# A change to a kernel

A Trainium2 kernel in raw Bass. Each change is traced through the code before it is run; then its result is given, and at the end why.

## The inputs

From the reference program:

~~~python
kernel_name = 'mk_flamingo_gated_d2_seqx_r4_679b9d'
~~~

The reference program's inputs, by name, type and shape:

~~~text
x: float32 [4, 1024, 256]
ctx_768: float32 [4, 77, 192]
g_xattn: float32 [2]
g_ffn: float32 [2]
L0_xattn_Wq: float32 [256, 256]
L0_xattn_bq: float32 [256]
L0_xattn_Wk: float32 [192, 256]
L0_xattn_bk: float32 [256]
L0_xattn_Wv: float32 [192, 256]
L0_xattn_bv: float32 [256]
L0_xattn_Wo: float32 [256, 256]
L0_xattn_bo: float32 [256]
L0_ffn_Wg: float32 [256, 8]
L0_ffn_W1: float32 [8, 256, 1024]
L0_ffn_b1: float32 [8, 1024]
L0_ffn_W2: float32 [8, 1024, 256]
L0_ffn_b2: float32 [8, 256]
L1_xattn_w_q: float32 [256, 1024]
L1_xattn_w_kv: float32 [192, 2048]
L1_xattn_w_out: float32 [1024, 256]
L1_xattn_b_out: float32 [256]
L1_ffn_W_in: float32 [256, 1024]
L1_ffn_b_in: float32 [1024]
L1_ffn_W_out: float32 [1024, 256]
L1_ffn_b_out: float32 [256]
~~~

## The kernel

This version passes the check below. Parts that the changes do not touch are left out, as marked.

~~~python
from contextlib import ExitStack
import concourse.bass as bass
from concourse import mybir
F32 = mybir.dt.float32
BF16 = mybir.dt.bfloat16
I32 = mybir.dt.int32
I16 = mybir.dt.int16
U32 = mybir.dt.uint32
ALU = mybir.AluOpType
ACT = mybir.ActivationFunctionType
AX = mybir.AxisListType.X
RMAX = bass.bass_isa.ReduceOp.max
P = 128
B, N, D = 4, 1024, 256
KEYS, DC = 77, 192
TILES = B * N // P
TPB = N // P
KD = D // P
HEADS = 16
ROWS = HEADS * KEYS
RCH = -(-ROWS // P)
CTX_K = [(0, P), (P, DC - P)]
REPS = 3
HPB = 6
SB = [(j * HPB, min(HEADS, (j + 1) * HPB)) for j in range(-(-HEADS // HPB))]
E, F, TOPK = 8, 1024, 2
# ... lines 27 to 34 stand in the diff
def wait(eng, sem, value):
    if isinstance(value, int) and value <= 0:
        return
    eng.wait_ge(sem, value)
def counted(eng, value):
    return value if isinstance(value, int) else eng.snap(eng.to_reg(value))
# ... lines 41 to 43 left out
    def sb(self, name, shape, dt=F32):
        return self.ctx.enter_context(self.nc.sbuf_tensor(f"{self.tag}_{name}", shape, dt))
# ... lines 46 to 68 left out
def prologue(nc, io, C):
    with ExitStack() as ctx:
# ... lines 71 to 102 left out
        def _(dve):
# ... lines 104 to 108 left out
            dve.wait_ge(copied, 2 * B)
# ... lines 110 to 115 left out
def attention(nc, C, x_in, x_out, w, gate_col, split, v_dram):
# ... lines 117 to 126 left out
    with ExitStack() as ctx:
# ... lines 128 to 162 left out
        ps_x, ps_q = ps_xq[:, 0:D], ps_xq[:, D:2 * D]
# ... lines 164 to 181 left out
        def has(T):
            return 0 <= T < TILES
# ... lines 184 to 236 left out
        def _(pool):
# ... lines 238 to 251 left out
            for g, mine in vgroups:
                at, part = blocks[mine[0]][0] * P - g * hpg * KEYS, vmask[:, mine[0]:mine[-1] + 1, :]
# ... lines 254 to 256 left out
            for g, mine in vgroups:
                at, part = blocks[mine[0]][0] * P - g * hpg * KEYS, vmask[:, mine[0]:mine[-1] + 1, :]
# ... lines 259 to 264 left out
            def slot(T, t, b):
# ... lines 266 to 268 left out
                if has(T):
# ... lines 270 to 273 left out
                    at, cols = T // 2, slice(u * 512, (u + 1) * 512)
# ... lines 275 to 289 left out
        def _(pe):
# ... lines 291 to 314 left out
            def slot(T, t, b):
# ... lines 316 to 356 left out
                if has(T - 2):
# ... lines 358 to 361 left out
                    for g in range(ng):
                        mine = [i for i, (c, gg) in enumerate(blocks) if gg == g]
# ... lines 364 to 380 left out
        def _(act):
# ... lines 382 to 396 left out
            def slot(T, t, b):
# ... lines 398 to 402 left out
                if has(T):
                    act.wait_ge(s["q_done"], T + 1)
                    wait(act, s["scores_done"], NSB * T)
                    for g in range(ng):
                        ins = act.activation(qT[:, g, :], ps_q[:, g * P:(g + 1) * P], ACT.Identity, bias=bq[:, g:g + 1])
# ... lines 408 to 420 left out
                if has(T - 2):
                    wait(act, s["pv_done"], T - 2)
                    for j in range(3):
                        act.wait_ge(s["turned_p"], 3 * (T - 2) + j + 1)
                        if j < 2:
                            ins = act.activation(pT[:, 4 * j:4 * j + 4, :].rearrange("p c t -> p (c t)"), ps_p[:, j, :],
                                                 ACT.Copy)
                        else:
                            last = ROWS - (RCH - 1) * P
                            act.activation(pT[:, RCH - 2, :], ps_p[:, 2, 0:P], ACT.Copy)
                            ins = act.activation(pT[0:last, RCH - 1, :], ps_p[0:last, 2, P:2 * P], ACT.Copy)
# ... lines 432 to 446 left out
        def _(dve):
# ... lines 448 to 460 left out
            def block_keys(b):
                wait(dve, s["scores_done"], NSB * TPB * (b - 1))
                if b:
                    dve.wait_ge(s["kT_done"], 1)
                    rows = kT[:, :, b, :]
                else:
                    dve.wait_ge(s["mask_step"], 5)
                    dve.wait_ge(s["k_proj"], 1)
                    rows = ps_p[:, 0, 0:ng * KEYS].rearrange("p (g k) -> p g k", g=ng)
                dve.tensor_tensor(kblk[:, b % 2, :, :].rearrange("p g (h k) -> p g h k", k=KEYS),
                                  rows.unsqueeze(2).broadcast_to((P, ng, hpg, KEYS)),
                                  kmask[:, :].unsqueeze(1).unsqueeze(3).broadcast_to((P, ng, hpg, KEYS)),
                                  ALU.mult).then_inc(s["k_done"], 1)
            def block_values(b):
# ... lines 475 to 478 left out
                for g, mine in vgroups:
                    i0, n, c0 = mine[0], len(mine), blocks[mine[0]][0]
                    ins = dve.tensor_tensor(vblk[:, b % 2, i0:i0 + n, :].rearrange("p i (h d) -> p i h d", d=dh),
                                            v_flat[:, b, c0:c0 + n, :].unsqueeze(2).broadcast_to((P, n, hpg, dh)),
                                            vmask[:, i0:i0 + n, :].unsqueeze(3).broadcast_to((P, n, hpg, dh)), ALU.mult)
                ins.then_inc(s["v_done"], 1)
            def sums(T, v):
                dve.wait_ge(s["exp_done"], T + 1)
                dve.tensor_reduce(ssum[:, :], z[:, T % NZ, :].rearrange("p (h k) -> p h k", k=KEYS), AX,
                                  ALU.add).then_inc(s["sum_done"], 1)
# ... lines 489 to 497 left out
            def slot(T, t, b):
# ... lines 499 to 511 left out
                if has(T - SKEW):
# ... lines 513 to 518 left out
                    dve.scalar_tensor_tensor(out=xo[:, v, :], in0=ps_o, scalar=C.gate[:, gate_col:gate_col + 1],
                                             in1=x[:, (t - SKEW) % RING, :], op0=ALU.mult,
                                             op1=ALU.add).then_inc(s["xo_done"], 1)
# ... lines 522 to 529 left out
                if has(T):
# ... lines 531 to 536 left out
                    for j, (h0, h1) in enumerate(SB):
                        dve.scalar_tensor_tensor(
# ... lines 539 to 541 left out
                            op0=ALU.max, op1=ALU.subtract).then_inc(s["z_done"], 1)
            run(dve, slot)
def routing(nc, C, x1_dram, xn_dram, wg, w, folded):
# ... lines 545 to 552 left out
    RING_H = PAIRS_H // 2
# ... lines 554 to 563 left out
    with ExitStack() as ctx:
# ... lines 565 to 572 left out
        vst = m.sb("vst", [P, 2, B, D])
        wg_sb = m.sb("wg", [P, KD, 32])
        stats = m.sb("stats", [P, CH, 6])
        mv = m.sb("mv", [P, TILES, 2])
        veps = m.sb("veps", [P, TILES])
        rstd = m.sb("rstd", [P, TILES])
        lT = m.sb("lT", [P, 2, P])
        lower = m.sb("lower", [P, P])
        iota_i = m.sb("iota_i", [P, P], I32)
        iota = m.sb("iota", [P, P])
        token_i = m.sb("token_i", [P, TILES], I32)
        token = m.sb("token", [P, TILES])
        rank_i = m.sb("rank_i", [P, E], I32)
        rank = m.sb("rank", [P, E])
# ... lines 587 to 600 stand in the diff
        big = [m.sb(f"big{i}", [P, TILES, E]) for i in range(2)]
        hot = m.sb("hot", [P, TOPK, TILES, E])
        both = m.sb("both", [P, TILES, E])
        run_n = [m.sb(f"run_n{i}", [P, E, TILES]) for i in range(2)]
        pad = m.sb("pad", [P, 4 * 2 * KD * P - 7 * TILES * E])
        with ExitStack() as early:
            x = Mem(nc, early, C.sems, "route").sb("x", [P, TILES, D])
# ... lines 608 to 614 stand in the diff
        ps_x = m.ps("ps_x", [P, 2, 512])
        ps_lT = m.ps("ps_lT", [P, 512])
        ps_l = m.ps("ps_l", [P, 512])
        ps_f = m.ps("ps_f", [P, NF, 512])
        ps_inv = ps_l[:, P:P + 2 * NSUB]
        ps_n = ps_x[:, 0, :].rearrange("p (a n) -> p a n", a=2)
# ... lines 621 to 625 left out
        C.rows_stored, C.row_chunks = xn_stored, NCH // 2
# ... lines 627 to 642 left out
        def _(sp):
# ... lines 644 to 679 left out
            sp.dma_start(wg_sb[:, :, 0:E], wg.rearrange("(k p) e -> p k e", p=P)).then_inc(s["wg_in"], 16)
# ... lines 681 to 714 left out
        def _(pool):
            pool.memset(lower[:, :], 1.0).then_inc(s["const_step"], 1)
            pool.iota(iota_i[:, :], pattern=[[1, P]], base=0, channel_multiplier=0).then_inc(s["const_step"], 1)
            pool.iota(token_i[:, :], pattern=[[P, TILES]], base=0, channel_multiplier=1).then_inc(s["const_step"], 1)
            pool.iota(rank_i[:, :], pattern=[[-1, E]], base=E, channel_multiplier=0).then_inc(s["const_step"], 1)
# ... lines 720 to 722 left out
            pool.tensor_copy(iota[:, :], iota_i[:, :]).then_inc(s["const_step"], 1)
# ... lines 724 to 737 left out
        def _(pe):
# ... lines 739 to 761 left out
            def project(g):
# ... lines 763 to 767 left out
                for i in range(2):
                    at = bank(proj_at[g] + i)
# ... lines 770 to 774 left out
                at = bank(proj_at[g] + 2)
                for k in range(KD):
                    rows = wq[:, u, k, :] if g < RING_H else wq_late[:, k, cols]
# ... lines 778 to 865 left out
        def _(act):
# ... lines 867 to 871 left out
            def fold_keys(g):
                for k in range(KD):
                    wait(act, k_stored[k], 16 * g)
                    for i in range(2):
                        fill = out_at[g] + 2 * k + i
                        act.wait_ge(filled, fill + 1)
                        act.activation(kst[:, k, :, i * KEYS:(i + 1) * KEYS],
                                       ps_f[:, fill % NF, 0:B * KEYS].rearrange("p (b n) -> p b n", b=B),
                                       ACT.Copy).then_inc(emptied, 1)
            def fold_values(g):
                for q in range(4):
# ... lines 883 to 886 left out
                    act.activation(vst[0:KEYS, i, 2 * pair:2 * pair + 2, :].rearrange("p b d -> p (b d)"),
                                   ps_f[0:KEYS, fill % NF, :], ACT.Copy).then_inc(emptied, 1)
            def high(i):
                act.wait_ge(s["turned"], i + 1)
                wait(act, s["lT_done"], i // 2 - 1)
                act.activation(xT[:, i % 4, :], ps_x[:, i % 2, :], ACT.Copy).then_inc(s["xT_done"], 1)
            project(0)
            for q in range(QUADS + 2):
# ... lines 895 to 897 left out
                if 1 <= q <= QUADS:
                    act.wait_ge(s["lT_done"], q)
                    wait(act, s["logits_done"], q - 2)
                    act.activation(lT[:, (q - 1) % 2, :], ps_lT[:, 0:P], ACT.Copy).then_inc(s["lT_copied"], 1)
# ... lines 902 to 939 left out
        def _(dve):
            def statistics(b):
# ... lines 942 to 950 left out
                dve.tensor_scalar(veps[:, b * CH:(b + 1) * CH], mv[:, b * CH:(b + 1) * CH, 1], EPS, None,
                                  ALU.add).then_inc(s["veps_done"], 1)
            dve.memset(wg_sb[:, :, :], 0.0).then_inc(s["wg_zero"], 1)
            statistics(0)
            for b in range(NCH):
# ... lines 956 to 958 left out
                for t in range(CH):
                    T = b * CH + t
                    dve.tensor_scalar(x[:, T, :], x[:, T, :], mv[:, T, 0:1], rstd[:, T:T + 1], ALU.subtract,
                                      ALU.mult).then_inc(s["xn_done"], 1)
            steps = [0]
            def link(ins):
                steps[0] += 1
                ins.then_inc(s["step"], 1)
                dve.wait_ge(s["step"], steps[0])
            def over(ap, n):
                return ap.unsqueeze(2).broadcast_to((P, ap.shape[1], n))
# ... lines 970 to 974 left out
            for c in range(TOPK):
                link(dve.tensor_reduce(top[:, c, :], sig[:, :, :], AX, ALU.max))
                link(dve.tensor_tensor(big[0][:, :, :], sig[:, :, :], over(top[:, c, :], E), ALU.is_equal))
                link(dve.tensor_tensor(big[1][:, :, :], big[0][:, :, :], rank_b, ALU.mult))
                link(dve.tensor_reduce(first[:, :], big[1][:, :, :], AX, ALU.max))
                link(dve.tensor_tensor(hot[:, c, :, :], rank_b, over(first[:, :], E), ALU.is_equal))
                if c == 0:
                    link(dve.scalar_tensor_tensor(out=sig[:, :, :], in0=hot[:, c, :, :], scalar=-4.0, in1=sig[:, :, :],
                                                  op0=ALU.mult, op1=ALU.add))
            link(dve.tensor_tensor(both[:, :, :], hot[:, 0, :, :], hot[:, 1, :, :], ALU.add))
            dve.wait_ge(s["step"], steps[0])
            dve.tensor_scalar(C.top[:, :, :], top[:, :, :], C.gate[:, 2:3], None, ALU.mult).then_inc(s["both_done"], 1)
            dve.wait_ge(s["counted"], 1)
            link(dve.tensor_copy(run_n[0][:, :, :], ps_n[:, 1, :].rearrange("p (t e) -> p e t", e=E)))
            cur, d = 0, 1
            while d < TILES:
                link(dve.tensor_copy(run_n[1 - cur][:, :, 0:d], run_n[cur][:, :, 0:d]))
# ... lines 992 to 1013 stand in the diff
            link(dve.tensor_copy(C.slots[:, :, :], slot_f[:, :, :]))
            link(dve.tensor_scalar(part_i[:, 0, :, :], C.slots[:, :, :], P.bit_length() - 1, None, ALU.arith_shift_right))
# ... lines 1016 to 1025 stand in the diff
                tiles = bass.ds(q * RI, RI)
                for which, n, out, done in ((0, NSUB, high_hot, "high_done"), (1, P, low_hot, "low_done")):
                    dve.tensor_tensor(out[:, v, :, :, :], iota[:, 0:n].unsqueeze(1).unsqueeze(1).broadcast_to((P, TOPK, RI, n)),
# ... lines 1029 to 1034 stand in the diff
def experts(nc, C, xn_dram, y_dram, split, b1, b2, w_in, w_out, folded):
    HB = FCH // 2
    COLS = B * KD * ROWS
    PIECES = 28
    PW = 2 * COLS // PIECES
    WROWS = ((0, 3), (3, 6), (6, 8))
    AMAX0 = 0
    COLS_IN = 2 * P
# ... lines 1043 to 1048 left out
    with ExitStack() as ctx:
# ... lines 1050 to 1054 left out
        w1_now = m.sb("w1_now", [P, 2, KD, 2, F], BF16)
        b1_now = m.sb("b1_now", [P, 2, FCH])
        xg = m.sb("xg", [P, 2, SUB, D])
        xhi = m.sb("xhi", [P, KD, SLOT_T], BF16)
        xlo = m.sb("xlo", [P, KD, SLOT_T], BF16)
        h = m.sb("h", [P, FCH, SLOT_T])
        hhi = m.sb("hhi", [P, 2, FCH, SLOT_T], BF16)
        hlo = m.sb("hlo", [P, 2, FCH, SLOT_T], BF16)
        y = m.sb("y", [P, SUB, D])
        yb = m.sb("yb", [P, SUB, D])
        job_in = m.sb("job_in", [P, 2, WIN])
        job_hi = m.sb("job_hi", [P, 2, WIN], BF16)
        job_lo = m.sb("job_lo", [P, 2, PW], BF16)
        in_scales = m.sb("in_scales", [P, F])
        amax = m.sb("amax", [P, 2, FCH])
        inv = m.sb("inv", [P, 2, FCH])
        w_scale = m.sb("w_scale", [P, 2, FCH])
# ... lines 1072 to 1077 stand in the diff
        s = {n: m.sem(n) for n in names}
        gathered = [[m.sem(f"gathered{v}_{u}") for u in range(SUB)] for v in range(2)]
        stored = [m.sem(f"stored{u}") for u in range(SUB)]
        job_loaded = [m.sem(f"job_loaded{i}") for i in range(2)]
        job_stored = [m.sem(f"job_stored{i}") for i in range(2)]
        C.slots_stored = stored
        for sem in stored:
            C.sems.remove(sem)
        block = ctx.enter_context(nc.Block())
        def run(eng, step):
            for j in range(NST + 1):
                step(j, j % 2, j // 2)
        def outputs_before(n):
# ... lines 1091 to 1097 stand in the diff
            def fold_piece(n):
                which, at = divmod((n - SPLIT0) * PW, COLS)
                return ("k", "v")[which], slice(at, at + PW)
            def load_job(n):
                if n >= 2:
# ... lines 1103 to 1122 left out
            def store_job(n):
# ... lines 1124 to 1139 left out
                elif IN0 <= n:
                    at = (n - IN0) * F // 2
                    sp.dma_start(folded["wi_q"][:, at:at + F // 2], job_hi[:, n % 2, 0:F // 2]).then_inc(job_stored[n % 2], 16)
            for u in range(SUB):
# ... lines 1144 to 1146 left out
            load_job(0)
            load_job(1)
            def step(j, v, n):
                if 1 <= j <= JOBS:
                    store_job(j - 1)
# ... lines 1152 to 1163 stand in the diff
        def _(pool):
            def step(j, v, n):
                if not has(j):
# ... lines 1167 to 1178 stand in the diff
            run(pool, step)
        @block.tensor
        def _(pe):
            def turn_x(j, v, n):
# ... lines 1183 to 1189 stand in the diff
                                          xg[:, v, u, k * P:(k + 1) * P], C.ident[:, :])
                mm.then_inc(s["turned_x"], 1)
            def turn_w(n, v):
                pe.wait_ge(job_loaded[v], 16 * (n // 2 + 1))
                for f in range(2):
                    for k in range(KD):
                        at = k * COLS_IN + f * P
                        mm = pe.transpose(ps_x[:, v, f * D + k * P:f * D + (k + 1) * P], job_in[:, v, at:at + P], C.ident[:, :])
                mm.then_inc(s["w_turned"], 1)
            def first(j, v):
                pe.wait_ge(s["w1_now_done"], j + 1)
                pe.wait_ge(s["xhi_done"], j + 1)
                pe.wait_ge(s["xlo_done"], j + 1)
                for i in range(HB):
                    wait(pe, s["gelu_done"], HB * (j - 1) + i + 1)
# ... lines 1205 to 1228 stand in the diff
            pe.wait_ge(s["bias_in"], 16)
            pe.transpose(ps_y[:, 0, 0:E * FCH], b1_rows[:, :], C.ident[0:E * FCH, 0:E * FCH]).then_inc(s["b1_turned"], 1)
            pe.wait_ge(s["b1_done"], 1)
            def step(j, v, n):
                if isinstance(j, int) and j == 0:
# ... lines 1234 to 1240 left out
                if has(j - 1):
                    second(j - 1, 1 - v, pe.value_load(C.expert[0:1, bass.ds(j - 1, 1)], min_val=0, max_val=E - 1))
            run(pe, step)
        @block.scalar
        def _(act):
            act.wait_ge(s["b1_turned"], 1)
            act.activation(b1T[:, :, :].rearrange("p e c -> p (e c)"), ps_y[:, 0, 0:E * FCH], ACT.Copy).then_inc(s["b1_done"], 1)
# ... lines 1248 to 1270 stand in the diff
                if SPLIT0 <= j < OUT0:
                    act.wait_ge(job_loaded[v], 16 * (n + 1))
                    wait(act, job_stored[v], outputs_before(j))
                    act.activation(job_hi[:, v, 0:PW], job_in[:, v, 0:PW], ACT.Copy).then_inc(s["job_high"], 1)
            run(act, step)
        @block.vector
        def _(dve):
            def weights(j, v, e):
                wait(dve, s["h_done"], HB * (j - 1))
                dve.tensor_copy(w1_now[:, v, :, :, :].rearrange("p k c f -> p (k c f)"),
                                w1s[:, bass.ds(e * KD, KD), :, :].rearrange("p k c f -> p (k c f)")).then_inc(s["w1_now_done"], 1)
                dve.wait_ge(s["b1_done"], 1)
                wait(dve, s["gelu_done"], HB * (j - 1))
                dve.tensor_copy(b1_now[:, v, :], b1T[:, bass.ds(e, 1), :].rearrange("p o f -> p (o f)")
                                ).then_inc(s["b1_now_done"], 1)
# ... lines 1286 to 1293 stand in the diff
            def link(ins):
                steps[0] += 1
                ins.then_inc(s["w_step"], 1)
                dve.wait_ge(s["w_step"], steps[0])
            def scales(i, f0, f1):
                c = slice(f0, f1)
                link(dve.tensor_scalar(amax[:, i, c], amax[:, i, c], 1e-8, None, ALU.max))
                link(dve.reciprocal(inv[:, i, c], amax[:, i, c]))
                link(dve.tensor_scalar(w_scale[:, i, c], inv[:, i, c], 127.0, None, ALU.mult))
            def integers(n, v, size):
                part = job_in[:, v, 0:size]
                link(dve.tensor_scalar(part, part, MAGIC, 127.0, ALU.subtract, ALU.min))
                wait(dve, job_stored[v], outputs_before(n))
                dve.tensor_scalar(job_hi[:, v, 0:size], part, -128.0, None, ALU.max).then_inc(s["job_done"], 1)
            def job(n, v, turn):
# ... lines 1309 to 1316 left out
                elif n < OUT0:
                    dve.wait_ge(s["job_high"], n - SPLIT0 + 1)
                    dve.tensor_tensor(job_lo[:, v, :], job_in[:, v, 0:PW], job_hi[:, v, 0:PW],
                                      ALU.subtract).then_inc(s["job_done"], 1)
                elif n < IN0:
# ... lines 1322 to 1326 left out
                    for f in range(f0, f1):
                        part = job_in[:, v, (f - f0) * D:(f - f0 + 1) * D]
                        ins = dve.tensor_scalar(part, part, w_scale[:, 1, f:f + 1], MAGIC, ALU.mult, ALU.add)
# ... lines 1330 to 1333 left out
                elif n < JOBS:
# ... lines 1335 to 1337 left out
                    at = (n - IN0) % 2 * F // 2
                    link(dve.tensor_tensor(part, part, in_scales[:, at:at + F // 2], ALU.mult))
                    link(dve.tensor_scalar(part, part, MAGIC, None, ALU.add))
                    integers(n, v, F // 2)
            def step(j, v, n):
                if isinstance(j, int) and j == 0:
                    weights(0, 0, expert(0))
                    low_x(0, 0)
                if has(j + 1):
                    weights(j + 1, 1 - v, expert(j + 1))
                if has(j):
# ... lines 1349 to 1371 stand in the diff
                job(j, v, n)
            run(dve, step)
def folded_attention(nc, C, x1_dram, y_dram, x_out, folded, bo, gate_col, b_next, gate_next, b_in):
    RING, GR, LAST, AHEAD = 8, 4, 4, 4
    NSB = len(SB)
    with ExitStack() as ctx:
# ... lines 1378 to 1382 left out
        yg = m.sb("yg", [P, GR, TOPK, D])
# ... lines 1384 to 1392 left out
        xhi = m.sb("xhi", [P, 2, KD, P], BF16)
        xlo = m.sb("xlo", [P, 2, KD, P], BF16)
# ... lines 1395 to 1403 left out
        ps_x = m.ps("ps_x", [P, 512])
# ... lines 1405 to 1408 left out
        gathered = [[m.sem(f"gathered{r}_{c}") for c in range(TOPK)] for r in range(GR)]
# ... lines 1410 to 1422 left out
        def has(T):
            return not isinstance(T, int) or 0 <= T < TILES
        @block.sync
        def _(sp):
            def load(T, r):
                sp.dma_start(x[:, r, :], x1_dram[bass.ds(T * P, P), :]).then_inc(x_loaded[r], 16)
# ... lines 1429 to 1432 left out
            def load_values(b):
                whole = (RCH - 1) * P
                for hl, name in enumerate(("vhi", "vlo")):
                    rows = folded[name].rearrange("p c -> (p c)").rearrange("(b n d) -> b n d", b=B, d=D)[b]
                    sp.dma_start(v_now[:, b % 2, hl, 0:RCH - 1, :], rows[0:whole, :].rearrange("(c p) d -> p c d", p=P)
                                 ).then_inc(v_loaded[b % 2], 16)
                    sp.dma_start(v_now[0:ROWS - whole, b % 2, hl, RCH - 1, :], rows[whole:ROWS, :]).then_inc(v_loaded[b % 2], 16)
# ... lines 1440 to 1453 left out
            def slot(T, t, b):
                if has(T - 3):
                    sp.wait_ge(s["xob_done"], T - 2)
                    sp.dma_start(x_out[bass.ds((T - 3) * P, P), :], xob[:, (t - 3) % 2, :]).then_inc(x_stored[(t - 3) % 2], 16)
# ... lines 1458 to 1464 left out
                if t == 4 and b == B - 1:
# ... lines 1466 to 1468 left out
            for i in range(2):
                sp.wait_ge(x_stored[i], 16 * TILES // 2)
        @block.gpsimd
        def _(pool):
            def power(T, u):
                pool.wait_ge(s["veps_done"], T + 1)
                pool.tensor_tensor(rstd[:, u:u + 1], veps[:, u:u + 1], C.half[:, 0:1], ALU.pow).then_inc(s["rstd_done"], 1)
            def gather(T, r, turn):
                if has(T - GR):
                    pool.wait_ge(s["x2_done"], T - GR + 1)
# ... lines 1479 to 1485 stand in the diff
            for T in range(3):
                gather(T, T, 0)
            power(0, 0)
            power(1, 1)
            pool.wait_ge(bias_in, 32)
            for i, col in enumerate((gate_col, gate_next)):
                pool.tensor_scalar(gbo[:, i, :], gbo[:, i, :], C.gate[:, col:col + 1], None, ALU.mult).then_inc(gbo_done, 1)
            pool.wait_ge(gbo_done, 2)
            def slot(T, t, b):
                if has(T - 1):
# ... lines 1496 to 1498 left out
                    pool.tensor_tensor(zt, zt, rsum[:, w, :].unsqueeze(2).broadcast_to((P, HEADS, KEYS)),
                                       ALU.mult).then_inc(s["norm_done"], 1)
                if has(T):
                    pool.wait_ge(s["xn_done"], T + 1)
                    pool.tensor_tensor(x[:, t, :], x[:, t, :], gbo[:, 0, :], ALU.add).then_inc(s["xb_done"], 1)
# ... lines 1504 to 1507 left out
                if has(T - 3):
# ... lines 1509 to 1516 left out
                    pool.tensor_tensor(xob[:, v, :], xo[:, v, :], gbo[:, 1, :], ALU.add).then_inc(s["xob_done"], 1)
            run(pool, slot)
        @block.tensor
        def _(pe):
            def turn_x(T, u):
                pe.wait_ge(s["xn_done"], T + 1)
                wait(pe, s["xlo_done"], T)
# ... lines 1524 to 1527 left out
            def slot(T, t, b):
# ... lines 1529 to 1539 left out
                if has(T):
                    if t == 0:
                        pe.wait_ge(k_loaded[b % 2], 16 * 2 * (b // 2 + 1))
                    pe.wait_ge(s["xlo_done"], T + 1)
# ... lines 1544 to 1569 left out
        def _(act):
            def high_x(T, u):
                act.wait_ge(s["turned_x"], T + 1)
                wait(act, s["scores_done"], NSB * (T - 1))
                act.activation(xhi[:, u, :, :].rearrange("p k t -> p (k t)"), ps_x[:, 0:D],
                               ACT.Copy).then_inc(s["xhi_done"], 1)
            high_x(0, 0)
            def slot(T, t, b):
                u = t % 2
                if has(T - 2):
                    wait(act, s["o_done"], T - 2)
                    for j, c0, c1, n in full:
                        if c0 < RCH - 1:
                            act.wait_ge(s["turned_p"], 3 * (T - 2) + j + 1)
                        ins = act.activation(phi[0:n, c0:c1, :].rearrange("p c t -> p (c t)"),
                                             ps_p[0:n, j, c0 % 4 * P:(c0 % 4 + c1 - c0) * P], ACT.Copy)
                        if c1 != RCH - 1:
                            ins.then_inc(s["phi_done"], 1)
                def exponentials(j):
# ... lines 1589 to 1591 left out
                    for h in range(*SB[j]):
                        ins = act.activation(z[:, u, h * KEYS:(h + 1) * KEYS],
                                             ps_sc[:, j, (h - SB[j][0]) * KEYS:(h - SB[j][0] + 1) * KEYS], ACT.Exp,
                                             bias=nmx[:, h:h + 1], accum_out=ssum[:, u, h:h + 1])
                    ins.then_inc(s["exp_done"], 1)
# ... lines 1597 to 1605 left out
        def _(dve):
# ... lines 1607 to 1642 left out
            def slot(T, t, b):
# ... lines 1644 to 1666 left out
                for bank, (h0, h1) in enumerate(SB):
                    if has(T - 2):
                        for j, c0, c1, n in full:
                            if j == bank:
                                if c0 < RCH - 1:
                                    dve.wait_ge(s["phi_done"], 3 * (T - 2) + j + 1)
                                ins = dve.tensor_tensor(plo[0:n, c0:c1, :].rearrange("p c t -> p (c t)"),
# ... lines 1674 to 1712 left out
def ffn(nc, C, x3_dram, out_dram):
    G = 4
    NG = TILES // G
    GT = G * P
    with ExitStack() as octx:
# ... lines 1718 to 1731 left out
        with ExitStack() as ctx:
# ... lines 1733 to 1741 left out
            xhi = m.sb("xhi", [P, 2, KD, GT], BF16)
            xlo = m.sb("xlo", [P, 2, KD, GT], BF16)
            ps_x = m.ps("ps_x", [P, 2, 2, 512])
            ps_h = m.ps("ps_h", [P, 4, 512])
# ... lines 1746 to 1757 left out
            def has(g):
                return not isinstance(g, int) or 0 <= g < NG
# ... lines 1760 to 1852 left out
        with ExitStack() as ctx:
# ... lines 1854 to 1856 left out
            hhi = m.sb("hhi", [P, 2, FCH, GT], BF16)
            hlo = m.sb("hlo", [P, 2, FCH, GT], BF16)
# ... lines 1859 to 1865 left out
            stored = [[m.sem(f"stored{v}_{r}") for r in range(G)] for v in range(2)]
# ... lines 1867 to 1871 left out
            def has(g):
                return 0 <= g < NG
            def group(g, f0, f1):
                return hid[:, f0:f1, g * GT:(g + 1) * GT]
            def hidden(g, f):
# ... lines 1877 to 1975 left out
def program(nc, io, out):
    x1_dram, x3_dram, xn_dram = (nc.dram_tensor(n, (B * N, D), F32).ap() for n in ("x1", "x3", "xn2"))
    y_dram = nc.dram_tensor("y_slots", (NSUB * P, D), F32).ap()
    cols = B * KD * ROWS
    folded = {n: nc.dram_tensor(f"fold_{n}", (P, cols), F32).ap() for n in ("k32", "v32")}
    folded.update({n: nc.dram_tensor(f"fold_{n}", (P, cols), BF16).ap() for n in ("khi", "klo", "vhi", "vlo")})
    folded.update({n: nc.dram_tensor(f"fold_{n}", (P, KD * F), BF16).ap() for n in ("wi_q", "wo_q")})
    folded["scales"] = nc.dram_tensor("fold_scales", (F,), F32).ap()
# ... lines 1984 to 1987 left out
        C = Consts()
        C.sems = []
        m = Mem(nc, ctx, C.sems, "all")
        C.ident = m.sb("ident", [P, P])
        C.ones = m.sb("ones", [P, P])
        C.half = m.sb("half", [P, TPB])
        C.gate = m.sb("gate", [P, 4])
        C.ctxT = m.sb("ctxT", [P, 2, B, KEYS])
        C.top = m.sb("top", [P, TOPK, TILES])
        C.slots = m.sb("slots", [P, TOPK, TILES], I32)
        C.expert = m.sb("expert", [P, NST], I32)
        C.token_of = m.sb("token_of", [P, NSUB], I32)
        C.wi_step = m.sb("wi_step", [P, FCH])
        C.wo_step = m.sb("wo_step", [P, FCH])
# ... lines 2002 to 2013 left out
        C.wi_q = m.sb("wi_q", [P, KD, F], BF16)
        C.wo_q = m.sb("wo_q", [P, FCH, D], BF16)
        C.b_in = m.sb("b_in", [P, FCH])
        C.xn4 = m.sb("xn4", [P, TILES, D])
        C.xn4_max = m.sb("xn4_max", [P, TILES])
# ... lines 2019 to 2041 left out
~~~

## The check

Each version is built for the chip and then run in the instruction-level simulator with its race detector on. The run must end, and the outputs must be finite and agree with the reference within bounds. A version can fail by a data race, a semaphore race, a deadlock, NaN or inf, wrong values, a read of memory that it has not written, or a refusal by the build. The simulator fills memory that was never written with NaN and refuses most reads of bytes that still belong to an earlier tile.

## Change 1, to the kernel above

~~~diff
--- before.py
+++ after.py
@@ -27,8 +27,10 @@
 FCH = F // P
 SLOT_T = 256
 SUB = SLOT_T // P
-NST = (B * N * TOPK + E * (SLOT_T - 1)) // SLOT_T
-NSUB = NST * SUB
+NSUB = (B * N * TOPK + E * (P - 1)) // P
+SINGLES = E + 1
+NPAIR = (NSUB - SINGLES) // SUB
+NST = NPAIR + SINGLES
 EPS = 1e-5
 CLAMP = 10000.0
 MAGIC = 1.5 * 2.0 ** 23
@@ -587,14 +589,21 @@
         sig = m.sb("sig", [P, TILES, E])
         top = m.sb("top", [P, TOPK, TILES])
         first = m.sb("first", [P, TILES])
-        tiles_f = m.sb("tiles_f", [P, E])
-        tiles_i = m.sb("tiles_i", [P, E], I32)
-        ends = [m.sb(f"ends{i}", [P, E]) for i in range(2)]
-        starts = m.sb("starts", [P, E])
+        subs_i = m.sb("subs_i", [P, E], I32)
+        tiles_i = m.sb("tiles_i", [P, 2, E], I32)
+        tiles_f = m.sb("tiles_f", [P, 2, E])
+        ends = [m.sb(f"ends{i}", [P, 2, E]) for i in range(2)]
+        starts = m.sb("starts", [P, 2, E])
+        single_at = m.sb("single_at", [P, 1])
+        single_slot = m.sb("single_slot", [P, E])
+        odd_shift = m.sb("odd_shift", [P, E])
+        edges = m.sb("edges", [P, 2, E])
+        sub_of = m.sb("sub_of", [P, NST])
+        passed = m.sb("passed", [P, 2, NST])
+        wrapped = m.sb("wrapped", [P, NST])
         slot_f = m.sb("slot_f", [P, TOPK, TILES])
         part_i = m.sb("part_i", [P, 2, TOPK, TILES], I32)
         part = m.sb("part", [P, 2, TOPK, TILES])
-        expert_f = m.sb("expert_f", [P, NST])
         tile_first = m.sb("tile_first", [P, NSUB])
         with ExitStack() as early:
             xT = Mem(nc, early, C.sems, "route").sb("xT", [P, 4, 2 * KD * P])
@@ -608,7 +617,7 @@
         wkv_late = m.sb("wkv_late", [P, 2, 2, LATE * P])
         wq_late = m.sb("wq_late", [P, KD, LATE * P])
         wo_late = m.sb("wo_late", [P, LATE, D])
-        past = m.sb("past", [P, NST, E])
+        past = m.sb("past", [P, 2, NST, E])
         low_hot = m.sb("low_hot", [P, 2, TOPK, RI, P], BF16)
         high_hot = m.sb("high_hot", [P, 2, TOPK, RI, NSUB], BF16)
         high_tok = m.sb("high_tok", [P, 2, TOPK, RI, 2, NSUB], BF16)
@@ -992,22 +1001,35 @@
                 link(dve.tensor_tensor(run_n[1 - cur][:, :, d:TILES], run_n[cur][:, :, d:TILES],
                                        run_n[cur][:, :, 0:TILES - d], ALU.add))
                 cur, d = 1 - cur, 2 * d
-            link(dve.tensor_scalar(tiles_i[:, :], run_n[cur][:, :, TILES - 1], float(SLOT_T - 1), None, ALU.add))
-            link(dve.tensor_scalar(tiles_i[:, :], tiles_i[:, :], SLOT_T.bit_length() - 1, None, ALU.arith_shift_right))
-            link(dve.tensor_copy(tiles_f[:, :], tiles_i[:, :]))
-            link(dve.tensor_copy(ends[0][:, :], tiles_f[:, :]))
+            link(dve.tensor_scalar(subs_i[:, :], run_n[cur][:, :, TILES - 1], float(P - 1), None, ALU.add))
+            link(dve.tensor_scalar(subs_i[:, :], subs_i[:, :], P.bit_length() - 1, None, ALU.arith_shift_right))
+            link(dve.tensor_scalar(tiles_i[:, 0, :], subs_i[:, :], 1, None, ALU.arith_shift_right))
+            link(dve.tensor_scalar(tiles_i[:, 1, :], subs_i[:, :], 1, None, ALU.bitwise_and))
+            link(dve.tensor_copy(tiles_f[:, :, :], tiles_i[:, :, :]))
+            link(dve.tensor_copy(ends[0][:, :, :], tiles_i[:, :, :]))
             ec, d = 0, 1
             while d < E:
-                link(dve.tensor_copy(ends[1 - ec][:, 0:d], ends[ec][:, 0:d]))
-                link(dve.tensor_tensor(ends[1 - ec][:, d:E], ends[ec][:, d:E], ends[ec][:, 0:E - d], ALU.add))
+                link(dve.tensor_copy(ends[1 - ec][:, :, 0:d], ends[ec][:, :, 0:d]))
+                link(dve.tensor_tensor(ends[1 - ec][:, :, d:E], ends[ec][:, :, d:E], ends[ec][:, :, 0:E - d], ALU.add))
                 ec, d = 1 - ec, 2 * d
-            link(dve.tensor_tensor(starts[:, :], ends[ec][:, :], tiles_f[:, :], ALU.subtract))
+            link(dve.tensor_tensor(starts[:, :, :], ends[ec][:, :, :], tiles_f[:, :, :], ALU.subtract))
+            link(dve.tensor_scalar(single_at[:, :], ends[ec][:, 0, E - 1:E], float(SUB), float(SUB * NPAIR), ALU.mult, ALU.max))
+            link(dve.tensor_scalar(single_slot[:, :], starts[:, 1, :], single_at[:, 0:1], float(P), ALU.add, ALU.mult))
+            link(dve.scalar_tensor_tensor(out=odd_shift[:, :], in0=ends[ec][:, 0, :], scalar=-float(SLOT_T), in1=single_slot[:, :],
+                                          op0=ALU.mult, op1=ALU.add))
             link(dve.tensor_tensor(run_n[1 - cur][:, :, :], run_n[cur][:, :, :],
                                    ps_n[:, 1, :].rearrange("p (t e) -> p e t", e=E), ALU.subtract))
             link(dve.tensor_tensor(big[0][:, :, :], run_n[1 - cur][:, :, :].rearrange("p e t -> p t e"),
                                    ps_n[:, 0, :].rearrange("p (t e) -> p t e", e=E), ALU.add))
-            link(dve.scalar_tensor_tensor(out=big[1][:, :, :], in0=starts[:, :].unsqueeze(1).broadcast_to((P, TILES, E)),
-                                          scalar=float(SLOT_T), in1=big[0][:, :, :], op0=ALU.mult, op1=ALU.add))
+            odd = run_n[cur][:, :, :].rearrange("p e t -> p (e t)").rearrange("p (t e) -> p t e", e=E)
+            def by_expert(ap):
+                return ap.unsqueeze(1).broadcast_to((P, TILES, E))
+            link(dve.scalar_tensor_tensor(out=odd, in0=by_expert(tiles_f[:, 0, :]), scalar=float(SLOT_T), in1=big[0][:, :, :],
+                                          op0=ALU.mult, op1=ALU.is_le))
+            link(dve.tensor_tensor(odd, odd, by_expert(odd_shift[:, :]), ALU.mult))
+            link(dve.scalar_tensor_tensor(out=big[1][:, :, :], in0=by_expert(starts[:, 0, :]), scalar=float(SLOT_T),
+                                          in1=big[0][:, :, :], op0=ALU.mult, op1=ALU.add))
+            link(dve.tensor_tensor(big[1][:, :, :], big[1][:, :, :], odd, ALU.add))
             for c in range(TOPK):
                 link(dve.tensor_tensor(big[0][:, :, :], big[1][:, :, :], hot[:, c, :, :], ALU.mult))
                 link(dve.tensor_reduce(slot_f[:, c, :], big[0][:, :, :], AX, ALU.add))
@@ -1016,10 +1038,6 @@
             link(dve.tensor_scalar(part_i[:, 1, :, :], C.slots[:, :, :], P - 1, None, ALU.bitwise_and))
             link(dve.tensor_copy(part[:, :, :, :], part_i[:, :, :, :]))
             dve.wait_ge(xn_stored[1], 16 * (NCH // 2))
-            link(dve.tensor_tensor(past[:, :, :], ends[ec][:, :].unsqueeze(1).broadcast_to((P, NST, E)),
-                                   over(iota[:, 0:NST], E), ALU.is_le))
-            link(dve.tensor_reduce(expert_f[:, :], past[:, :, :], AX, ALU.add))
-            link(dve.tensor_scalar(C.expert[:, :], expert_f[:, :], float(E - 1), None, ALU.min))
             def one_hots(q, v):
                 if not isinstance(q, int) or q >= 2:
                     dve.wait_ge(s["inv_done"], q - 1)
@@ -1029,6 +1047,18 @@
                                       part[:, which, :, tiles].unsqueeze(3).broadcast_to((P, TOPK, RI, n)),
                                       ALU.is_equal).then_inc(s[done], 1)
             run_inversion(one_hots)
+            link(dve.tensor_scalar(sub_of[:, 0:NPAIR], iota[:, 0:NPAIR], float(SUB), None, ALU.mult))
+            link(dve.tensor_scalar(sub_of[:, NPAIR:NST], iota[:, NPAIR:NST], float((SUB - 1) * NPAIR), None, ALU.add))
+            link(dve.tensor_scalar(edges[:, 0, :], ends[ec][:, 0, :], float(SUB), None, ALU.mult))
+            link(dve.tensor_scalar(edges[:, 1, :], ends[ec][:, 1, :], single_at[:, 0:1], None, ALU.add))
+            for i in range(2):
+                link(dve.tensor_tensor(past[:, i, :, :], edges[:, i, :].unsqueeze(1).broadcast_to((P, NST, E)),
+                                       over(sub_of[:, :], E), ALU.is_le))
+            link(dve.tensor_reduce(passed[:, :, :], past[:, :, :, :], AX, ALU.add))
+            link(dve.tensor_scalar(wrapped[:, :], passed[:, 0, :], float(E), -float(E), ALU.is_ge, ALU.mult))
+            link(dve.tensor_tensor(wrapped[:, :], wrapped[:, :], passed[:, 0, :], ALU.add))
+            link(dve.tensor_tensor(wrapped[:, :], wrapped[:, :], passed[:, 1, :], ALU.add))
+            link(dve.tensor_scalar(C.expert[:, :], wrapped[:, :], float(E - 1), None, ALU.min))
             dve.wait_ge(s["inv_done"], NRI)
             link(dve.tensor_scalar(tile_first[:, :], ps_inv[:, NSUB:2 * NSUB], float(P), None, ALU.mult))
             link(dve.tensor_tensor(C.token_of[:, :], ps_inv[:, 0:NSUB], tile_first[:, :], ALU.add))
@@ -1072,6 +1102,8 @@
         ps_x = m.ps("ps_x", [P, 2, 512])
         ps_h = m.ps("ps_h", [P, HB, 512])
         ps_y = m.ps("ps_y", [P, SUB, 512])
+        rows = ps_x[:, :, :].rearrange("p v (k t) -> p v k t", k=KD)
+        hidden = ps_h[:, :, :].rearrange("p i (f t) -> p i f t", f=2)
         names = ("bias_in", "b2_in", "b1_turned", "b1_done", "b1_now_done", "w1_now_done", "turned_x", "xhi_done",
                  "xlo_done", "h_done", "gelu_done", "hhi_done", "hlo_done", "y_done", "y_low", "y_sum",
                  "w_turned", "job_high", "job_done", "w_step", "scale_out", "scale_in")
@@ -1091,7 +1123,13 @@
             sizes = [0 if q < SPLIT0 else 2 if q < OUT0 else 1 for q in range(n) if q % 2 == n % 2]
             return 16 * sum(sizes)
         def has(j):
-            return not isinstance(j, int) or 0 <= j < NST
+            return 0 <= j < NST
+        def subs(j):
+            return range(SUB if j < NPAIR else 1)
+        def sub_at(j):
+            return max(0, min(j, NPAIR) * SUB + max(0, j - NPAIR))
+        def slots(j):
+            return slice(0, len(subs(j)) * P)
         @block.sync
         def _(sp):
             sp.dma_start(b1_rows[:, :], b1.rearrange("e (c f) -> (e c) f", f=P)).then_inc(s["bias_in"], 16)
@@ -1152,12 +1190,13 @@
                     if j + 1 < JOBS:
                         load_job(j + 1)
                 if has(j - 1):
-                    for u in range(SUB):
-                        sp.wait_ge(s["y_sum"], (j - 1) * SUB + u + 1)
-                        sp.dma_start(y_dram[bass.ds((j - 1) * SLOT_T + u * P, P), :], y[:, u, :]).then_inc(stored[u], 16)
+                    for u in subs(j - 1):
+                        at = sub_at(j - 1) + u
+                        sp.wait_ge(s["y_sum"], at + 1)
+                        sp.dma_start(y_dram[at * P:(at + 1) * P, :], y[:, u, :]).then_inc(stored[u], 16)
             run(sp, step)
             for u in range(SUB):
-                sp.wait_ge(stored[u], 16 * NST)
+                sp.wait_ge(stored[u], 16 * (NST, NPAIR)[u])
             for i in range(2):
                 sp.wait_ge(job_stored[i], outputs_before(JOBS + (JOBS + i) % 2))
         @block.gpsimd
@@ -1167,12 +1206,12 @@
                     return
                 if has(j - 2):
                     pool.wait_ge(s["turned_x"], j - 1)
-                    for u in range(SUB):
+                    for u in subs(j - 2):
                         pool.wait_ge(gathered[v][u], 16 * n)
-                for u in range(SUB):
+                for u in subs(j):
                     for stored_rows in C.rows_stored:
                         pool.wait_ge(stored_rows, 16 * C.row_chunks)
-                    at = C.token_of[:, j * SUB + u:j * SUB + u + 1]
+                    at = C.token_of[:, sub_at(j) + u:sub_at(j) + u + 1]
                     pool.indirect_dma_start(out=xg[:, v, u, :], out_offset=None, in_=xn_dram[:, :],
                                             in_offset=bass.IndirectOffsetOnAxis(ap=at.bitcast(U32), axis=0)
                                             ).then_inc(gathered[v][u], 16)
@@ -1183,7 +1222,7 @@
                 wait(pe, s["xlo_done"], j - 1)
                 if 2 <= j < 2 + SPLIT0:
                     pe.wait_ge(s["job_done"], j - 1)
-                for u in range(SUB):
+                for u in subs(j):
                     pe.wait_ge(gathered[v][u], 16 * (n + 1))
                     for k in range(KD):
                         mm = pe.transpose(ps_x[:, v, k * SLOT_T + u * P:k * SLOT_T + (u + 1) * P],
@@ -1205,24 +1244,25 @@
                     for f in (2 * i, 2 * i + 1):
                         parts = [(k, hl, xx) for k in range(KD) for hl, xx in ((0, xhi), (0, xlo), (1, xhi))]
                         for q, (k, hl, xx) in enumerate(parts):
-                            mm = pe.matmul(ps_h[:, i, f % 2 * SLOT_T:(f % 2 + 1) * SLOT_T],
-                                           w1_now[:, v, k, hl, f * P:(f + 1) * P], xx[:, k, :],
+                            mm = pe.matmul(hidden[:, i, f % 2, slots(j)],
+                                           w1_now[:, v, k, hl, f * P:(f + 1) * P], xx[:, k, slots(j)],
                                            start=(q == 0), stop=(q == len(parts) - 1))
                     mm.then_inc(s["h_done"], 1)
             def second(j, v, e):
-                for u in range(SUB):
-                    wait(pe, s["y_sum"], SUB * (j - 1) + u + 1)
-                    slots = slice(u * P, (u + 1) * P)
+                for u in subs(j):
+                    if has(j - 1):
+                        pe.wait_ge(s["y_sum"], sub_at(j - 1) + u + 1)
+                    mine = slice(u * P, (u + 1) * P)
                     for f in range(FCH):
                         if u == 0 and f % 2 == 0:
                             pe.wait_ge(s["hhi_done"], HB * j + f // 2 + 1)
-                        pe.matmul(ps_y[:, u, :], hhi[:, v, f, slots],
+                        pe.matmul(ps_y[:, u, :], hhi[:, v, f, mine],
                                   w2s[:, bass.ds(e * FCH + f, 1), 0:2 * D].rearrange("p o f -> p (o f)"),
                                   start=(f == 0), stop=False)
                     for f in range(FCH):
                         if u == 0 and f % 2 == 0:
                             pe.wait_ge(s["hlo_done"], HB * j + f // 2 + 1)
-                        mm = pe.matmul(ps_y[:, u, 0:D], hlo[:, v, f, slots],
+                        mm = pe.matmul(ps_y[:, u, 0:D], hlo[:, v, f, mine],
                                        w2s[:, bass.ds(e * FCH + f, 1), 0:D].rearrange("p o f -> p (o f)"),
                                        start=False, stop=(f == FCH - 1))
                     mm.then_inc(s["y_done"], 1)
@@ -1248,23 +1288,22 @@
             def high_x(j, v):
                 act.wait_ge(s["turned_x"], j + 1)
                 wait(act, s["h_done"], HB * j)
-                act.activation(xhi[:, :, :].rearrange("p k t -> p (k t)"), ps_x[:, v, :], ACT.Copy).then_inc(s["xhi_done"], 1)
+                act.activation(xhi[:, :, slots(j)], rows[:, v, :, slots(j)], ACT.Copy).then_inc(s["xhi_done"], 1)
             def step(j, v, n):
                 if isinstance(j, int) and j == 0:
                     high_x(0, 0)
                 if has(j):
                     act.wait_ge(s["b1_now_done"], j + 1)
-                    wait(act, s["y_done"], SUB * (j - 1))
+                    wait(act, s["y_done"], sub_at(j - 1))
                     for i in range(HB):
                         act.wait_ge(s["h_done"], HB * j + i + 1)
                         wait(act, s["hlo_done"], HB * (j - 1) + i + 1)
                         for f in (2 * i, 2 * i + 1):
-                            ins = act.activation(h[:, f, :], ps_h[:, i, f % 2 * SLOT_T:(f % 2 + 1) * SLOT_T],
+                            ins = act.activation(h[:, f, slots(j)], hidden[:, i, f % 2, slots(j)],
                                                  ACT.Gelu_apprx_tanh, bias=b1_now[:, v, f:f + 1])
                         ins.then_inc(s["gelu_done"], 1)
                         act.wait_ge(s["gelu_done"], HB * j + i + 1)
-                        act.activation(hhi[:, v, 2 * i:2 * i + 2, :].rearrange("p f t -> p (f t)"),
-                                       h[:, 2 * i:2 * i + 2, :].rearrange("p f t -> p (f t)"),
+                        act.activation(hhi[:, v, 2 * i:2 * i + 2, slots(j)], h[:, 2 * i:2 * i + 2, slots(j)],
                                        ACT.Copy).then_inc(s["hhi_done"], 1)
                 if has(j + 1):
                     high_x(j + 1, 1 - v)
@@ -1286,8 +1325,8 @@
             def low_x(j, v):
                 dve.wait_ge(s["xhi_done"], j + 1)
                 wait(dve, s["h_done"], HB * j)
-                dve.tensor_tensor(xlo[:, :, :].rearrange("p k t -> p (k t)"), ps_x[:, v, :],
-                                  xhi[:, :, :].rearrange("p k t -> p (k t)"), ALU.subtract).then_inc(s["xlo_done"], 1)
+                dve.tensor_tensor(xlo[:, :, slots(j)], rows[:, v, :, slots(j)], xhi[:, :, slots(j)],
+                                  ALU.subtract).then_inc(s["xlo_done"], 1)
             def expert(j):
                 return dve.value_load(C.expert[0:1, bass.ds(j, 1)], min_val=0, max_val=E - 1)
             steps = [0]
@@ -1349,23 +1388,22 @@
                     for i in range(HB):
                         dve.wait_ge(s["hhi_done"], HB * j + i + 1)
                         if i == 0:
-                            wait(dve, s["y_done"], SUB * (j - 1))
-                        dve.tensor_tensor(hlo[:, v, 2 * i:2 * i + 2, :].rearrange("p f t -> p (f t)"),
-                                          h[:, 2 * i:2 * i + 2, :].rearrange("p f t -> p (f t)"),
-                                          hhi[:, v, 2 * i:2 * i + 2, :].rearrange("p f t -> p (f t)"),
-                                          ALU.subtract).then_inc(s["hlo_done"], 1)
+                            wait(dve, s["y_done"], sub_at(j - 1))
+                        dve.tensor_tensor(hlo[:, v, 2 * i:2 * i + 2, slots(j)], h[:, 2 * i:2 * i + 2, slots(j)],
+                                          hhi[:, v, 2 * i:2 * i + 2, slots(j)], ALU.subtract).then_inc(s["hlo_done"], 1)
                 if has(j + 1):
                     low_x(j + 1, 1 - v)
                 if has(j - 1):
                     e = expert(j - 1)
                     if j == 1:
                         dve.wait_ge(s["b2_in"], 16)
-                    for u in range(SUB):
-                        dve.wait_ge(s["y_done"], SUB * (j - 1) + u + 1)
+                    for u in subs(j - 1):
+                        at = sub_at(j - 1) + u
+                        dve.wait_ge(s["y_done"], at + 1)
                         dve.tensor_tensor(yb[:, u, :], ps_y[:, u, D:2 * D],
                                           b2_all[:, bass.ds(e, 1), :].rearrange("p o d -> p (o d)"),
                                           ALU.add).then_inc(s["y_low"], 1)
-                        dve.wait_ge(s["y_low"], SUB * (j - 1) + u + 1)
+                        dve.wait_ge(s["y_low"], at + 1)
                         if has(j - 2):
                             dve.wait_ge(stored[u], 16 * (j - 1))
                         dve.tensor_tensor(y[:, u, :], ps_y[:, u, 0:D], yb[:, u, :], ALU.add).then_inc(s["y_sum"], 1)
@@ -1479,7 +1517,7 @@
                     for c in range(TOPK):
                         pool.wait_ge(gathered[r][c], 16 * turn)
                 for c in range(TOPK):
-                    pool.wait_ge(C.slots_stored[c], 16 * NST)
+                    pool.wait_ge(C.slots_stored[c], 16 * (NST, NPAIR)[c])
                     pool.indirect_dma_start(out=yg[:, r, c, :], out_offset=None, in_=y_dram[:, :],
                                             in_offset=bass.IndirectOffsetOnAxis(ap=C.slots[:, c, T:T + 1].bitcast(U32), axis=0)
                                             ).then_inc(gathered[r][c], 16)
~~~

### Trace

1. Hunks in order.
- Constants: NSUB, SINGLES, NPAIR, NST.
- Routing buffers: `subs_i`, paired `tiles_*`, `ends`, `starts`, plus `single_at`, `single_slot`, `odd_shift`, `edges`, `sub_of`, `passed`, `wrapped`; `expert_f` goes; `past` doubles.
- Routing arithmetic: pair and single counts, slot numbers, `odd` kept in `run_n[cur]`.
- The expert table moves behind `run_inversion`.
- Experts: views `rows` (ps_x) and `hidden` (ps_h); helpers `subs`, `sub_at`, `slots`; `has` loses its non-int arm.
- SP store, Pool gather, PE `turn_x`/`first`/`second`, ACT `high_x`/gelu/hhi, DVE `low_x`/hlo/y: ranges and semaphore values.
- `folded_attention`: wait on `slots_stored`.

2. Constants. B*N*TOPK = 8192. NSUB = (8192 + 1016)//128 = 9208//128 = 71 (71*128 = 9088). SINGLES = 9, NPAIR = 62//2 = 31, NST = 40. Subs covered: 62 + 9 = 71. With the sum of ceil(c/128) at most 71, every needed sub exists. `sub_at(40)` = 62 + 9 = 71, and the last tile, 39, starts at 70, so `y_dram[70*128:71*128]` ends exactly at NSUB*P.

3. Can pairs exceed 31? Yes, up to 35 if no expert is odd. `single_at = max(2*pairs, 62)` then moves the singles behind the last pair, and a pair beyond sub 62 falls on two single tiles. Total subs stay at most 71. With pairs at most 31, singles occupy at most 62..69. Both fit.

4. Slot arithmetic. `big[0]` is the rank within the expert. `odd` = (256*tiles0 <= rank). `odd_shift` = 128*(starts1 + single_at) - 256*ends0, where ends0 = starts0 + tiles0. Slot for an odd token: 256*starts0 + rank + shift = 128*(starts1 + single_at) + rank - 256*tiles0, the offset in its single sub. Example: 300 tokens give subs 3, tiles0 = 1, single 1; rank 256 lands at row 0 of the single, rank 255 at row 255 of the pair. For 200 tokens: subs 2, one pair, no odd token. Right.

5. Does `odd` destroy a live buffer? It overwrites `run_n[cur]`, whose last readers are the `subs_i` instruction and the subtraction into `run_n[1 - cur]`. The latter was linked before `big[0]`, and `link` waits on `step` after every instruction. `big[0]` reads `run_n[1 - cur]`, not the overwritten one. The view has 32*8 = 256 elements both ways. Safe; DVE read-after-write is covered by the semaphore that the Trainium skill's VectorE page asks for.

6. Operands. `subs_i` and `tiles_i` are int32 with integer shift and mask, like `part_i`. `tiles_i[:, 0, :]` and `[:, 1, :]` are both written before `tensor_copy` reads both halves. `ends` doubling writes 0:d and d:E of each half, so no column is unwritten. `single_at[:, 0:1]` is a [P, 1] fp32 scalar beside an immediate, a form the VectorE page allows. All new operands are SBUF. No second PSUM input appears.

7. Expert table. `sub_of[j]` = 2j for j < 31, and j + 31 from 31 on: j = 31 gives 62, j = 39 gives 70. In a pair tile: passed0 < 8; edges1 >= single_at >= 2*pairs > sub, so passed1 = 0; the expert is passed0. In a single: passed0 = 8, wrapped = -8 + 8 + passed1 = passed1. A zero-count expert has equal edges and is skipped. In a gap: 0. After the end: min(8, 7) = 7. All in 0..7, so `value_load` bounds hold. A pair that starts on sub 62 or later keeps the same expert for both subs because edges0 is even.

8. Does `past` or its neighbour overwrite x too early? It shares x's former space. `past` grows from 39*8*4 = 1248 to 2560 bytes and pushes `low_hot` along. `dve.wait_ge(xn_stored[1], 16 * (NCH // 2))` still precedes the one-hots, and `past` is now written later than before. The wait on `xn_stored[0]`, if any, is in left-out lines, so no fault can be drawn from it. `iota` is read by the one-hots before `sub_of` reads it.

9. NSUB = 71 is odd. `high_hot` rows become 142 bytes, bf16 aligned to 2, which the SBUF page requires and no more. `ps_inv` spans columns 128 to 270 of one bank. Slot high parts are at most 70. `token_of` has 71 columns and Pool reads `sub_at(j) + u` at most 70. `C.expert` and `token_of` are written by linked DVE instructions at the end of the routing.

10. Gather semaphores. `gathered[v][0]` rises on every tile of parity v, so 16*(n+1) holds to j = 39. `gathered[v][1]` rises only for j <= 30. PE uses `subs(j)`, Pool uses `subs(j - 2)`. At j = 32 Pool waits for tile 30: both u at 16*16, tiles 0, 2..30 being 16 gathers. At j = 33, tile 31 is single, so only u = 0. No wait exceeds its supply.

11. ps_y hand-over. `second(30)` raises `y_done` to 62; `second(31)` u = 0 waits `y_sum` >= 60 + 1 = 61, tile 30's u = 0 consumed. `second(32)` waits 62 + 1 = 63. DVE at j = 32 (tile 31) waits `y_done` 63, `y_low` 63, raises `y_sum` to 63; SP waits 63. At j = 0 `has(-1)` is false and nothing is waited on. ACT and DVE wait `sub_at(j - 1)` before reusing hhi/hlo: for j = 33, 63 means tiles 0..31 are done, tile 31 being that buffer's last reader. For j = 0, `sub_at(-1)` = 0 and `wait` returns.

12. Stores. `y[:, 1, :]` is written only for tiles up to 30; `stored[1]` >= 16*(j-1) is met by tiles 0..j-2. Totals: `stored[0]` 40 increments, `stored[1]` 31, matching `(NST, NPAIR)[u]` in SP and in `folded_attention`. Is c = 0's gather, waiting only on `stored[0]`, ahead of `stored[1]` rows? SP's own closing waits take both totals inside the experts' block before it ends.

13. Half-width tiles. For j >= 31 `slots(j)` = 0:128. `turn_x` writes ps_x columns 0:128 and 256:384, and `rows[:, v, :, 0:128]` names exactly those. xhi, xlo, the matmul moving operand, `hidden`, h, hhi and hlo all use the same slice, and `second` uses `mine` = 0:128. No stale half is read. Each `hidden` group stays in one bank; the second f's start clears bits but not the first f's finished data, as the PSUM page states.

14. Names. The local `slots` in `second` became `mine`, so the function is not shadowed there. Run loops pass Python ints (`for j in range(NST + 1)`), so the shorter `has` and the `subs` comparisons are fine. Jobs keep their step numbers and one more step exists.

15. Space. Routing gains under 1 KiB of small tiles; `high_hot` and `high_tok` shrink. Its total cannot be formed.

16. Weighing. No count, bound or lifetime was found broken. The riskiest access is the change-over at tile 31 on `stored`, `gathered` and `y_sum`. What remains is the unseen space and x-alias lines. The forecast is a pass.

Verdict before the run: it passes the check (chance of passing: 86 in 100).

### Result

The version passed the check. It also gave the right result on a Trainium2 chip.

## Why change 1 passed

A near version deadlocked:

~~~text
DeadlockException: Deadlock detected!
simulate(): machine quiescent with 5 timeline(s) still parked — deadlock:
  Core 0: PE waits for DVE, DVE waits for PE.
  The program has branches, so an instruction said to be still to come may never run.
  Core 0: PE is stuck at I-6458 (EventSemaphore, just before kernel.py:1258): exp_y_sum (Sem219) is 0 and must be >= 1. DVE I-14596 (TensorTensor, kernel.py:1408) would add 1, but comes 2 instructions after I-25648, where DVE is stuck; 70 more instructions would add to it.
[cut]
~~~

From that version to this one:

~~~diff
--- before.py
+++ after.py
@@ -1251,5 +1251,6 @@
             def second(j, v, e):
                 for u in subs(j):
-                    wait(pe, s["y_sum"], sub_at(j - 1) + u + 1 if u < len(subs(j - 1)) else 0)
+                    if has(j - 1):
+                        pe.wait_ge(s["y_sum"], sub_at(j - 1) + u + 1)
                     mine = slice(u * P, (u + 1) * P)
                     for f in range(FCH):
~~~

The fragile place is the first trip of PE's `second`. The old wait was `SUB * (j - 1) + u + 1`, which for tile 0 gives -1 and 0, and the helper `wait` returns on `value <= 0`. The new `sub_at` clamps with `max(0, ...)`, so `sub_at(-1)` is 0 and the same expression would give 1 for u = 0. The line `if has(j - 1):` keeps it right: `has(-1)` is false, so tile 0 waits for nothing, and tile 1 waits for `sub_at(0) + u + 1`, which is 1 and 2.

The near version lacked that guard. Its test `u < len(subs(j - 1))` does not help, because `subs(-1)` is `range(SUB)`: -1 is below `NPAIR`. PE therefore waited for `y_sum` >= 1 before tile 0's matmuls in `second`. The message says this: `exp_y_sum` is 0 and must be >= 1. The `y_sum` increment comes after DVE's `y_done` wait, and only `second` raises `y_done`. I-25648 is likely that wait; the message names only its engine.

The rule, from the code: a wait that was skipped because its value fell to zero or below needs an explicit guard once a clamp inside the expression makes that value positive. Dropping the `u` test costs nothing, since `subs(j)` is no longer than `subs(j - 1)`.

The trace in hindsight. Step 11 decided it: "At j = 0 `has(-1)` is false and nothing is waited on", followed by `sub_at(-1)` = 0 for the other engines, whose waits add nothing and so return. Step 16 ranked the change-over at tile 31 as the riskiest place, while the near version broke at tile 0, a place step 11 had closed without showing that the clamp makes the unguarded value 1. Steps 8 and 15 left doubts on unprinted lines, the alias with x and the space total; the pass settles both for the build and the simulator. Step 4 took the rank from `ps_n` as zero-based, though the lines that form it are left out; the right values support it. The chip run gave the right result too.

To carry over. When a semaphore count is rewritten through a helper that clamps at zero, recompute every wait for the first trip, above all those that add `u + 1` and were skipped before only because the value was not positive.
